# A change to a kernel

A Trainium2 kernel in raw Bass. Each change is traced through the code before it is run; then its result is given, and at the end why.

## The inputs

The reference program's inputs, by name, type and shape:

~~~text
x: float32 [32, 256, 128]
L0_tok_filt: float32 [8, 128]
L0_tok_W_k: float32 [1024, 64]
L0_tok_b_k: float32 [64]
L0_attn_Wq: float32 [64, 64]
L0_attn_bq: float32 [64]
L0_attn_Wk: float32 [64, 64]
L0_attn_bk: float32 [64]
L0_attn_Wv: float32 [64, 64]
L0_attn_bv: float32 [64]
L0_attn_Wo: float32 [64, 64]
L0_attn_bo: float32 [64]
L0_ffn_Wg: float32 [64, 8]
L0_ffn_bg: float32 [8]
L0_ffn_bias: float32 [8]
L0_ffn_W1: float32 [8, 64, 128]
L0_ffn_b1: float32 [8, 128]
L0_ffn_W2: float32 [8, 128, 64]
L0_ffn_b2: float32 [8, 64]
~~~

## The kernel

This version passes the check below. Parts that the changes do not touch are left out, as marked.

~~~python
from contextlib import ExitStack
import numpy as np
import concourse.bass as bass
from concourse import mybir
F32 = mybir.dt.float32
F32R = mybir.dt.float32r
U32 = mybir.dt.uint32
ALU = mybir.AluOpType
ACT = mybir.ActivationFunctionType
AX = mybir.AxisListType
SEQS, LEN, DIN = 32, 256, 128
TAPS, D = 8, 64
WIN = LEN - TAPS
HALF = WIN // 2
PAIR = 2
GROUPS = SEQS // PAIR
TOK = PAIR * WIN
EXPERTS, HID = 8, 128
EPAIRS = EXPERTS // 2
CHUNKS = 2 * PAIR
VCOLS = PAIR * D + 4
EPS = 1e-5
EXP_LN_SET = 6
KSCALE = D ** -0.5
HTAPS = TAPS // 2
SPAN = WIN + HTAPS
C_BTOK, C_BQ, C_BK, C_BO, C_B1, C_B2, C_FILT, C_BV = 0, 1, 2, 3, 4, 12, 16, 24
# ... lines 28 to 32 left out
def audio_tower(nc, xt, wtok, cols, const, wqk, wv, wot, rows, bdg, w1, w2, out, weights_dram):
    ctx = ExitStack()
    with ctx:
        def sb(name, shape, dt=F32):
            return ctx.enter_context(nc.sbuf_tensor(name, shape, dt))
        def bank(name):
            return ctx.enter_context(nc.psum_tensor(name, [128, 512], F32))
        def sem(name):
            return ctx.enter_context(nc.semaphore(name))
        wtok_sb = sb("wtok_sb", [128, TAPS, D])
        wconv = sb("wconv", [128, HTAPS, 2, D])
        wconv_hi = sb("wconv_hi", [128, HTAPS, 2 * D], F32R)
        wconv_lo = sb("wconv_lo", [128, HTAPS, 2 * D], F32R)
# ... lines 46 to 58 stand in the diff
        wval = sb("wval", [128, VCOLS])
        bval = sb("bval", [128, VCOLS])
        wg_sb = sb("wg_sb", [128, 2 * EXPERTS])
        w1_sb = sb("w1_sb", [128, EXPERTS, HID])
        w1_hi = sb("w1_hi", [128, EXPERTS, HID], F32R)
        w1_lo = sb("w1_lo", [128, EXPERTS, HID], F32R)
# ... lines 65 to 69 left out
        x_sb = [sb(f"x{i}", [128, PAIR, LEN]) for i in range(2)]
        x_hi = sb("x_hi", [128, PAIR, LEN], F32R)
        x_lo = sb("x_lo", [128, PAIR, LEN], F32R)
        late = sb("late", [D, PAIR, WIN])
        hsum = sb("hsum", [128, WIN])
        h = [sb(f"h{i}", [128, WIN]) for i in range(2)]
        h2 = [sb(f"h2_{i}", [128, WIN]) for i in range(2)]
        sq = [sb(f"sq{i}", [128, WIN]) for i in range(2)]
        lnv = [sb(f"lnv{i}", [128, WIN]) for i in range(2)]
# ... lines 79 to 88 stand in the diff
        nmax = sb("nmax", [128, PAIR, 2])
        psum_p = sb("psum_p", [128, PAIR, 2])
        rsum = sb("rsum", [128, PAIR, 2])
        rmask = sb("rmask", [128, PAIR, 2])
        p_sb = [sb(f"p{b}", [128, 2, WIN]) for b in range(PAIR)]
        pt_sb = [sb(f"pt{b}", [128, 2, WIN]) for b in range(PAIR)]
# ... lines 95 to 106 left out
        cw1 = sb("cw1", [128, CHUNKS, EXPERTS])
        cw2 = sb("cw2", [128, CHUNKS, EXPERTS])
        cw = sb("cw", [128, EXPERTS, CHUNKS])
        ct_sb = sb("ct_sb", [CHUNKS * EXPERTS, HALF])
        cb = sb("cb", [128, EPAIRS, TOK])
# ... lines 112 to 118 stand in the diff
        bank_b = bank("bank_b")
        par_conv = sem("par_conv")
        par_const = sem("par_const")
        par_attn = sem("par_attn")
        par_moe = sem("par_moe")
# ... lines 124 to 126 left out
        set_dve = sem("set_dve")
# ... lines 128 to 143 left out
        xn2_ready = sem("xn2_ready")
        thi = sem("thi")
        tlo = sem("tlo")
        xhi = sem("xhi")
        xlo = sem("xlo")
# ... lines 149 to 155 stand in the diff
        mask_ready = sem("mask_ready")
        sc_done = sem("sc_done")
        nmax_ready = sem("nmax_ready")
        ex_ready = sem("ex_ready")
        rs_ready = sem("rs_ready")
# ... lines 161 to 167 left out
        topk = sem("topk")
# ... lines 169 to 174 left out
        l1_done = sem("l1_done")
        hid_ready = [sem("hid_even"), sem("hid_odd")]
        y_done = sem("y_done")
# ... lines 178 to 183 left out
        TOPK = 10
        def after(eng, s, value):
            if not isinstance(value, int) or value > 0:
                eng.wait_ge(s, value)
        def hold(eng, s, value):
            eng.wait_ge(s, value)
            eng.sem_inc(passed, 1)
        def after_hold(eng, s, value):
            if not isinstance(value, int) or value > 0:
                hold(eng, s, value)
        def run(iteration, eng):
# ... lines 195 to 197 left out
            iteration(1, 1, True, True, True, True, False)
            with eng.Fori(0, (GROUPS - 4) // 2) as i:
                iteration(i * 2 + 2, 0, True, True, True, True, True)
                iteration(i * 2 + 3, 1, True, True, True, True, True)
            iteration(GROUPS - 2, 0, False, True, True, True, True)
# ... lines 203 to 212 stand in the diff
                after(eng, fin_done, m)
                eng.tensor_tensor(total[:, :], acc[0][:, :], acc[1][:, :], ALU.add).then_inc(sum_ready, 1)
            else:
                eng.wait_ge(sum_ready, 3 * m + p - 1)
                eng.tensor_tensor(total[:, :], total[:, :], acc[p % 2][:, :], ALU.add).then_inc(sum_ready, 1)
        block = ctx.enter_context(nc.Block())
        @block.sync
        def _(sp):
            sp.dma_start(wtok_sb[:, :, :], wtok).then_inc(par_conv, 16)
            sp.dma_start(cst[:, :], const).then_inc(par_const, 16)
            for dst, src in ((wqk_sb[0:D, :], wqk), (wqk_sb[D:128, :], wqk), (wv_sb[:, :], wv), (wot_sb[:, :], wot),
                             (row[:, :], rows)):
                sp.dma_start(dst, src).then_inc(par_attn, 16)
            for dst, src in ((w1_sb[0:D, :, :], w1), (w1_sb[D:128, :, :], w1), (w2_sb[:, :, :], w2),
                             (wg_sb[:, :], bdg)):
                sp.dma_start(dst, src).then_inc(par_moe, 16)
            def store_weights(m):
                hold(sp, ct_ready, m + 1)
                for half in range(2):
                    after_hold(sp, cb_in[half], 32 * m)
                sp.dma_start(weights_dram.rearrange("e (j t) -> (e j) t", j=CHUNKS),
                             ct_sb[:, :]).then_inc(ct_stored, 16)
            def spread(m, half):
                if half == 0:
                    hold(sp, ct_stored, 16 * m + 16)
                    after_hold(sp, acc_ready, 4 * m)
                for s in range(2):
                    src = weights_dram.rearrange("(p s) t -> s p t", s=2)[s:s + 1, 2 * half:2 * half + 2, :]
                    sp.dma_start(cb[s * D:s * D + D, 2 * half:2 * half + 2, :],
                                 src.to_broadcast([D, 2, TOK])).then_inc(cb_in[half], 16)
            def iteration(t, odd, d_, c_, n_, m_, f_):
                d, c, m, f = t + 2, t + 1, t - 1, t - 2
                if d_:
                    after_hold(sp, xh_ready, d - 1)
                    after_hold(sp, xl_ready, d - 1)
                    if not (isinstance(t, int) and d == 0):
                        sp.dma_start(x_sb[odd][:, :, :], xt[d]).then_inc(x_in[odd], 16)
                if m_:
                    store_weights(m)
                if f_:
                    hold(sp, out_ready, f + 1)
                    sp.dma_start(out[f], h2[odd][:, :]).then_inc(o_out[odd], 16)
# ... lines 255 to 263 stand in the diff
        @block.gpsimd
        def _(pool):
            pool.memset(eps[:, :], EPS).then_inc(set_pool, 1)
            def scale(n, b):
                pool.wait_ge(rm_ready, 2 * n + b + 1)
                pool.tensor_tensor(p_sb[b][0:HALF, :, :], p_sb[b][0:HALF, :, :],
                                   rmask[0:HALF, b, :].unsqueeze(2).to_broadcast([HALF, 2, WIN]),
                                   ALU.mult).then_inc(p_ready, 1)
            def iteration(t, odd, d_, c_, n_, m_, f_):
                d, n, m, f = t + 2, t, t - 1, t - 2
                if f_:
                    add(pool, f, 2)
                if n_:
                    scale(n, 0)
                    scale(n, 1)
                if d_:
                    pool.wait_ge(xh_ready, d + 1)
                    pool.tensor_tensor(x_lo[:, :, :], x_sb[odd][:, :, :], x_hi[:, :, :].bitcast(F32),
                                       ALU.subtract).then_inc(xl_ready, 1)
                if m_:
                    add(pool, m, 1)
            run(iteration, pool)
        @block.scalar
        def _(act):
# ... lines 288 to 290 left out
            act.dma_start(col[:, :], cols).then_inc(par_conv, 16)
            act.dma_start(x_sb[0][:, :, :], xt[0]).then_inc(x_in[0], 16)
            def exps(n, b):
                act.wait_ge(nmax_ready, 2 * n + b + 1)
                after(act, pt_done, 2 * n + b - 1)
                after(act, rs_ready, 2 * n + b - 1)
                for i in range(2):
                    last = act.activation(p_sb[b][0:HALF, i, :], bank_s[b][0:HALF, i * WIN:(i + 1) * WIN], ACT.Exp,
                                          bias=nmax[0:HALF, b, i:i + 1], accum_out=psum_p[0:HALF, b, i:i + 1])
                last.then_inc(ex_ready, 1)
            def relu(m, e):
# ... lines 302 to 308 stand in the diff
                after(act, var[which], g)
                act.activation(sq[which][:, :], src[:, 0:WIN], ACT.Square).then_inc(sqr[which], 1)
            def rsqrt(g, which, src, used):
                act.wait_ge(var[which], g + 1)
                act.activation(lnv[which][:, :], src[:, WIN:2 * WIN], ACT.Ln, bias=eps[:, :]).then_inc(lnd[which], 1)
# ... lines 314 to 322 stand in the diff
                act.activation(pt_sb[b][0:HALF, :, :], bank_s[b][0:HALF, 0:TOK].rearrange("p (a b) -> p a b", a=2),
                               ACT.Copy).then_inc(pt_ready, 1)
            def later_taps(c):
                act.wait_ge(conv_done, c + 1)
                after(act, hsum_ready, c)
                act.activation(late[:, :, :],
                               bank_a[D:128, 0:PAIR * SPAN].rearrange("p (a b) -> p a b", a=PAIR)[:, :, HTAPS:SPAN],
# ... lines 330 to 339 stand in the diff
                d, c, n, m = t + 2, t + 1, t, t - 1
                if m_:
                    relu(m, 1)
                if n_:
                    exps(n, 1)
                if m_:
                    relu(m, 2)
                    relu(m, 3)
                if c_:
                    rsqrt(c, 0, bank_b, xn_ready)
                if d_:
                    act.wait_ge(x_in[odd], 8 * (d - odd) + 16)
                    after(act, conv_done, d)
                    act.activation(x_hi[:, :, :], x_sb[odd][:, :, :], ACT.Copy).then_inc(xh_ready, 1)
# ... lines 354 to 360 stand in the diff
                if m_:
                    relu(m, 4)
                if c_:
                    high_queries_keys(c)
                if n_:
                    square(n, 1, bank_s[0])
                if m_:
                    relu(m, 5)
                if n_:
                    rsqrt(n, 1, bank_s[0], xn2_ready)
                if d_:
                    later_taps(d)
# ... lines 373 to 379 stand in the diff
                    act.wait_ge(hsum_ready, d + 1)
                    after(act, h2_ready, d - 1)
                    act.activation(h[odd][:, :], hsum[:, :], ACT.Relu).then_inc(h_ready, 1)
                if m_:
                    relu(m, 7)
                if n_:
                    act.wait_ge(dlt_ready, n + 1)
                    act.activation(eg[0:HALF, :], dlt[0:HALF, :], ACT.Exp).then_inc(eg_ready, 1)
                    relu(n, 0)
                if d_:
                    square(d, 0, bank_b)
                if c_:
                    exps(c, 0)
            run(iteration, act)
        @block.vector
        def _(dve):
            dve.memset(warm[:, :], 0.0).then_inc(warm_ready, 1)
            dve.wait_ge(par_conv, 16 * N_CONV)
            dve.tensor_tensor(wconv[:, :, :, :], wtok_sb[:, :, :].rearrange("p (s f) k -> p f s k", s=2),
                              col[:, C_FILT:C_FILT + TAPS].rearrange("p (s f) -> p f s", s=2).unsqueeze(3)
                              .to_broadcast([128, HTAPS, 2, D]), ALU.mult).then_inc(set_conv, 1)
            dve.wait_ge(set_conv, 1)
            wide_w = wconv[:, :, :, :].rearrange("p f s k -> p f (s k)")
            dve.tensor_copy(wconv_hi[:, :, :], wide_w).then_inc(set_conv, 1)
            dve.wait_ge(set_conv, 2)
            dve.tensor_tensor(wconv_lo[:, :, :], wide_w, wconv_hi[:, :, :].bitcast(F32),
# ... lines 406 to 421 stand in the diff
                    dve.tensor_copy(wval[rows_j, 130 + j:131 + j], wqk_sb[rows_j, D:D + 1])
                dve.tensor_tensor(gbias[:, :], row[:, R_BG:R_BG + 32], row[:, R_BIAS:R_BIAS + 32], ALU.add)
                dve.tensor_copy(bval[:, PAIR * D:VCOLS], row[:, R_QK0:R_QK0 + 4]).then_inc(set_dve, 1)
            def value_weights():
                dve.wait_ge(set_pe, 1)
                for b in range(PAIR):
                    rows_b = slice(b * D, b * D + D)
                    dve.tensor_copy(wval[rows_b, b * D:b * D + D], bank_y[0][rows_b, 0:D])
                    last = dve.tensor_copy(bval[:, b * D:b * D + D], bank_y[0][:, D:2 * D])
                last.then_inc(set_dve, 1)
# ... lines 432 to 446 stand in the diff
                after(dve, sum_ready, 3 * m + (-1, 0, 1, 1)[p])
                dve.scalar_tensor_tensor(out=acc[p % 2][:, :], in0=bank_y[p % 2][:, 0:TOK],
# ... lines 449 to 455 stand in the diff
            def recip(n, b):
                dve.wait_ge(ex_ready, 2 * n + b + 1)
                after(dve, p_ready, 2 * n + b - 1)
                dve.reciprocal(rsum[0:HALF, b, :], psum_p[0:HALF, b, :]).then_inc(rs_ready, 1)
                dve.wait_ge(rs_ready, 2 * n + b + 1)
                dve.wait_ge(mask_ready, n + 1)
                dve.tensor_tensor(rmask[0:HALF, b, :], rsum[0:HALF, b, :], mask[0:HALF, :, b],
                                  ALU.mult).then_inc(rm_ready, 1)
            T = slice(0, HALF)
            def by_chunk(a):
                return a.rearrange("p (a b) -> p a b", a=CHUNKS)
            def wide(a):
                return a.unsqueeze(2).to_broadcast([HALF, CHUNKS, EXPERTS])
            def seen(m, k):
                dve.wait_ge(topk, TOPK * m + k)
            def logits(m):
                dve.wait_ge(gate_done, m + 1)
                dve.tensor_tensor(lg[T, :, :].rearrange("p (b i) e -> p i b e", b=PAIR),
                                  bank_s[0][T, 0:CHUNKS * EXPERTS].rearrange("p (i b e) -> p i b e", i=2, b=PAIR),
                                  gbias[T, :].rearrange("p (i b e) -> p i b e", i=2, b=PAIR), ALU.add).then_inc(topk, 1)
            def largest(m):
                hold(dve, topk, TOPK * m + 1)
                for j in range(CHUNKS):
                    last = dve.max(top[T, j, :], lg[T, j, :])
                last.then_inc(topk, 1)
            def difference(m):
                seen(m, 2)
                dve.tensor_tensor(dlt[T, :], top[T, :, 1], top[T, :, 0], ALU.subtract).then_inc(dlt_ready, 1)
            def indices(m):
                for j in range(CHUNKS):
                    last = dve.max_index(topi[T, j, :], top[T, j, :], lg[T, j, :])
                last.then_inc(topk, 1)
            def denominator(m):
                seen(m, 3)
                dve.tensor_copy(topf[T, :, :], topi[T, :, 0:2]).then_inc(topk, 1)
                dve.wait_ge(eg_ready, m + 1)
                dve.tensor_scalar(den[T, :], eg[T, :], 1.0, None, ALU.add).then_inc(topk, 1)
            def one_hot(m):
                iota = by_chunk(row[T, R_IOTA:R_IOTA + 32])
                seen(m, 5)
                dve.reciprocal(gw1[T, :], den[T, :]).then_inc(topk, 1)
                dve.tensor_tensor(oh1[T, :, :], iota, wide(topf[T, :, 0]), ALU.is_equal)
                dve.tensor_tensor(oh2[T, :, :], iota, wide(topf[T, :, 1]), ALU.is_equal).then_inc(topk, 1)
            def weights(m):
                seen(m, 6)
                dve.tensor_tensor(gw2[T, :], eg[T, :], gw1[T, :], ALU.mult).then_inc(topk, 1)
                seen(m, 7)
                dve.tensor_tensor(cw1[T, :, :], oh1[T, :, :], wide(gw1[T, :]), ALU.mult)
            def second_weight(m):
                seen(m, 8)
                dve.tensor_tensor(cw2[T, :, :], oh2[T, :, :], wide(gw2[T, :]), ALU.mult).then_inc(topk, 1)
            def both_weights(m):
                seen(m, 9)
                after(dve, ct_done, m)
                dve.tensor_tensor(cw[T, :, :].rearrange("p e j -> p j e"), cw1[T, :, :], cw2[T, :, :],
                                  ALU.add).then_inc(topk, 1)
            def both_taps(c):
                dve.wait_ge(late_ready, c + 1)
                after(dve, h_ready, c)
                for b in range(PAIR):
                    last = dve.tensor_tensor(hsum[b * D:b * D + D, :], bank_a[0:D, b * SPAN:b * SPAN + WIN],
                                             late[:, b, :], ALU.add)
                last.then_inc(hsum_ready, 1)
            def keep_weights(m):
                dve.wait_ge(ct_done, m + 1)
                after(dve, ct_stored, 16 * m)
                dve.tensor_copy(ct_sb[:, :], bank_a[0:CHUNKS * EXPERTS, WIN:WIN + HALF]).then_inc(ct_ready, 1)
            def normalise(c):
                dve.wait_ge(rsd[0], c + 1)
                after(dve, v_done, c)
                after(dve, tlo, c)
                dve.tensor_tensor(xn[:, :], bank_b[:, 0:WIN], rstd[0][:, :], ALU.mult).then_inc(xn_ready, 1)
            def normalise_2(n):
                dve.wait_ge(rsd[1], n + 1)
                after(dve, gate_done, n)
                after(dve, xlo, n)
                dve.tensor_tensor(xn2[:, :], bank_s[0][:, 0:WIN], rstd[1][:, :], ALU.mult).then_inc(xn2_ready, 1)
            def keep_values(c):
                dve.wait_ge(v_done, c + 1)
                after(dve, pv_done, c)
                dve.tensor_tensor(v_sb[0:HALF, :, :],
                                  bank_s[1][0:HALF, 0:2 * VCOLS].rearrange("p (a b) -> p a b", a=2),
# ... lines 538 to 551 stand in the diff
                dve.tensor_scalar(kmask[0:HALF, :, :], v_sb[0:HALF, :, 130:132], 0.0, None,
                                  ALU.not_equal).then_inc(kmask_ready, 1)
                dve.wait_ge(kmask_ready, c + 1)
                dve.scalar_tensor_tensor(out=mask[0:HALF, :, :], in0=v_sb[0:HALF, :, 128:130], scalar=0.0,
                                         in1=kmask[0:HALF, :, :], op0=ALU.not_equal,
                                         op1=ALU.mult).then_inc(mask_ready, 1)
            def iteration(t, odd, d_, c_, n_, m_, f_):
# ... lines 559 to 561 left out
                if m_:
                    keep_weights(m)
                if f_:
                    add(dve, f, 3)
                if n_:
                    recip(n, 1)
                if c_:
                    normalise(c)
                if f_:
                    dve.wait_ge(fin_done, f + 1)
# ... lines 572 to 578 stand in the diff
                    dve.wait_ge(pv_done, n + 1)
                    after(dve, o_out[odd], 8 * (n - odd))
                    dve.scalar_tensor_tensor(out=h2[odd][:, :], in0=bank_s[0][:, 0:WIN], scalar=col[:, C_BO:C_BO + 1],
                                             in1=h[odd][:, :], op0=ALU.add, op1=ALU.add).then_inc(h2_ready, 1)
                if c_:
# ... lines 584 to 587 left out
                if m_:
                    weigh(m, 0)
                    weigh(m, 1)
                if c_:
                    keep_values(c)
                if n_:
                    normalise_2(n)
                if c_:
                    masks(c)
                if d_:
                    both_taps(d)
                    if isinstance(t, int) and d == 0:
                        attention_parameters()
# ... lines 601 to 607 stand in the diff
                if c_:
                    rowmax(c, 0)
                if n_:
                    denominator(n)
                if m_:
                    weigh(m, 2)
                if n_:
                    one_hot(n)
                if c_:
                    rowmax(c, 1)
                if n_:
                    weights(n)
                    second_weight(n)
                if c_:
                    recip(c, 0)
                if n_:
# ... lines 624 to 626 left out
        def _(pe):
            def bounded(groups):
                return min(groups, GROUPS) if isinstance(groups, int) else groups
            def conv(c, steps):
                passes = [(w, x, j) for w, x in ((wconv_hi, x_hi), (wconv_lo, x_hi), (wconv_hi, x_lo))
                          for j in range(HTAPS)]
                for k in steps:
                    w, x, j = passes[k]
                    if k == 0:
                        pe.wait_ge(xh_ready, c + 1)
                        after(pe, hsum_ready, c)
                        after(pe, ct_ready, c - 2)
                        after(pe, out_ready, c - 3)
                    if isinstance(c, int) and c == 0 and k == HTAPS:
                        pe.wait_ge(set_conv, 3)
                    if k == 2 * HTAPS:
                        pe.wait_ge(xl_ready, c + 1)
                    last = pe.matmul(bank_a[:, 0:PAIR * SPAN].rearrange("p (a b) -> p a b", a=PAIR), w[:, j, :],
# ... lines 645 to 662 stand in the diff
                for j in range(2):
                    for i in range(2):
                        at = j * WIN + i * HALF
                        last = pe.transpose(bank_s[b][0:HALF, at:at + HALF],
                                            p_sb[b][0:HALF, i, j * HALF:(j + 1) * HALF], ident[0:HALF, 0:HALF])
                last.then_inc(pt_done, 1)
            def turn_weights(m):
                pe.wait_ge(topk, TOPK * m + TOPK)
                pe.wait_ge(hsum_ready, bounded(m + 3))
                if isinstance(m, int) and m + 2 >= GROUPS:
                    pe.wait_ge(ct_ready, m)
                pe.transpose(bank_a[0:CHUNKS * EXPERTS, WIN:WIN + HALF], cw[0:HALF, :, :].rearrange("p e j -> p (e j)"),
                             ident[0:HALF, 0:HALF]).then_inc(ct_done, 1)
            def hidden(m, par, e):
                if e == 0:
# ... lines 678 to 686 stand in the diff
                after(pe, acc_ready, 4 * m + p - 1)
                for s in range(2):
                    last = pe.matmul(bank_y[p % 2][s * D:s * D + D, 0:TOK], w2_sb[:, 2 * p + s, :],
                                     hid[2 * (p % 2) + s][:, :], start=True, stop=True)
                last.then_inc(y_done, 1)
            def centre(g, which, dst, src):
                pe.matmul(dst[:, 0:WIN], center, src[:, :], start=True, stop=True).then_inc(cen[which], 1)
            def variance(g, which, dst):
                pe.wait_ge(sqr[which], g + 1)
# ... lines 696 to 708 stand in the diff
                pe.wait_ge(hsum_ready, bounded(f + 4))
                pe.wait_ge(ct_ready, bounded(f + 2))
                if isinstance(f, int) and f + 3 >= GROUPS:
                    pe.wait_ge(out_ready, f)
                for b in range(PAIR):
                    last = pe.matmul(bank_a[b * D:b * D + D, 0:WIN], fold, total[:, b * WIN:(b + 1) * WIN],
                                     start=True, stop=True)
                last.then_inc(fin_done, 1)
            def first_centre(c, par):
# ... lines 718 to 720 left out
                after(pe, qkl_ready, 2 * c)
                centre(c, 0, bank_b, h[par])
            def attend(n):
                pe.wait_ge(pt_ready, 2 * n + 2)
                for j in range(2):
                    for b in range(PAIR):
                        last = pe.matmul(bank_s[0][b * D:b * D + D, 0:WIN], v_sb[0:HALF, j, b * D:b * D + D],
                                         pt_sb[b][0:HALF, j, :], start=(j == 0), stop=(j == 1))
                last.then_inc(pv_done, 1)
# ... lines 730 to 740 stand in the diff
                    last = pe.matmul(bank_s[1][0:HALF, i * VCOLS:(i + 1) * VCOLS], xn[:, i * HALF:(i + 1) * HALF],
                                     wval[:, :], start=True, stop=True)
                last.then_inc(v_done, 1)
            def iteration(t, odd, d_, c_, n_, m_, f_):
                d, c, n, m, f = t + 2, t + 1, t, t - 1, t - 2
# ... lines 746 to 753 stand in the diff
                    expert_out(f, 3)
                if c_:
                    variance(c, 0, bank_b)
                if m_:
                    hidden(m, even, 2)
                    hidden(m, even, 3)
                    turn_weights(m)
                    expert_out(m, 0)
                if n_:
                    turn_p(n, 0)
                if f_:
                    fold_halves(f)
                if m_:
                    expert_out(m, 1)
                if n_:
                    turn_p(n, 1)
                if m_:
                    hidden(m, even, 4)
                if d_:
                    conv(d, range(0, 2))
                if c_:
                    if isinstance(t, int) and c == 0:
                        parameter_products()
                    queries_keys(c)
                if n_:
                    attend(n)
                if d_:
                    conv(d, range(2, 4))
                if m_:
                    hidden(m, even, 5)
                if d_:
                    conv(d, range(4, 6))
                if n_:
                    pe.wait_ge(h2_ready, n + 1)
                    centre(n, 1, bank_s[0], h2[odd])
                if d_:
                    conv(d, range(6, 10))
                if n_:
                    variance(n, 1, bank_s[0])
                if c_:
                    values(c)
                if d_:
                    conv(d, range(10, 12))
                if m_:
                    hidden(m, even, 6)
                    hidden(m, even, 7)
                if n_:
# ... lines 801 to 807 stand in the diff
                    last.then_inc(gate_done, 1)
# ... lines 809 to 815 stand in the diff
def constants():
    half = np.arange(128) // D
    same = (half[:, None] == half[None, :]).astype(np.float32)
    eye = np.eye(128, dtype=np.float32)
# ... lines 820 to 824 left out
def kernel(x, L0_tok_filt, L0_tok_W_k, L0_tok_b_k, L0_attn_Wq, L0_attn_bq, L0_attn_Wk, L0_attn_bk, L0_attn_Wv,
# ... lines 826 to 846 left out
    arrays = {
        "xt": a["x"].reshape(GROUPS, PAIR, LEN, DIN).transpose(0, 3, 1, 2),
# ... lines 849 to 862 left out
    out = nc.dram_tensor("out", [GROUPS, 128, WIN], F32, kind="ExternalOutput").ap()
    weights_dram = nc.dram_tensor("weights", [EXPERTS, TOK], F32).ap()
    audio_tower(nc, *aps, out, weights_dram)
    r = run_bass_kernel_spmd(nc, [arrays], core_ids=[0])
    return r.results[0]["out"].reshape(SEQS, D, WIN).transpose(0, 2, 1)
~~~

## The check

Each version is built for the chip and then run in the instruction-level simulator with its race detector on. The run must end, and the outputs must be finite and agree with the reference within bounds. A version can fail by a data race, a semaphore race, a deadlock, NaN or inf, wrong values, a read of memory that it has not written, or a refusal by the build. The simulator fills memory that was never written with NaN and refuses most reads of bytes that still belong to an earlier tile. The race detector takes semaphore waits and drains, with what follows from them, as order. Queue order serves between TensorE's matmuls and transposes, except in the row-tile case below; on another engine it does not order a compute instruction's write after an earlier compute instruction's read, whatever the distance. It also counts as data races, when nothing orders them, two engines on one PSUM bank and 32-partition quadrant, reads included; two matmuls from different row tiles of one tiling mode into one bank and quadrant; and two Pool instructions in which different Q7 cores both read or both write the same 16 partitions, the cores being counted from each operand's start partition. A wait on an engine's compute instruction covers its earlier compute instructions. Most reads of SBUF or PSUM bytes last written under another tensor's name are refused, padding included.

## Change 1, to the kernel above

~~~diff
--- before.py
+++ after.py
@@ -46,13 +46,13 @@
         col = sb("col", [128, NCOLS])
         row = sb("row", [128, NROWS])
         cst = sb("cst", [128, NCONST])
-        bqk = sb("bqk", [128, 1])
+        bks = sb("bks", [128, 1])
         eps = sb("eps", [128, 1])
         warm = sb("warm", [128, 128])
         wqk_sb = sb("wqk_sb", [128, 2 * D])
-        wqk_s = sb("wqk_s", [128, 2 * D])
-        wqk_hi = sb("wqk_hi", [128, 2 * D], F32R)
-        wqk_lo = sb("wqk_lo", [128, 2 * D], F32R)
+        wqk_d = sb("wqk_d", [128, 2, 128])
+        wqk_hi = sb("wqk_hi", [128, 2, 128], F32R)
+        wqk_lo = sb("wqk_lo", [128, 2, 128], F32R)
         wv_sb = sb("wv_sb", [D, D])
         wot_sb = sb("wot_sb", [D, D])
         bv_wide = sb("bv_wide", [D, 128])
@@ -79,10 +79,14 @@
         rstd = [sb(f"rstd{i}", [128, WIN]) for i in range(2)]
         xn = sb("xn", [128, WIN])
         xn2 = sb("xn2", [128, WIN])
-        ts = sb("ts", [128, TOK], F32R)
-        xs = [sb(f"xs{i}", [128, TOK], F32R) for i in range(2)]
-        qs = sb("qs", [128, TOK], F32R)
-        kk = sb("kk", [128, 2, TOK], F32R)
+        xn_hi = sb("xn_hi", [128, WIN], F32R)
+        xn_lo = sb("xn_lo", [128, WIN], F32R)
+        xs_hi = [sb(f"xs_hi{i}", [128, WIN], F32R) for i in range(2)]
+        xs_lo = [sb(f"xs_lo{i}", [128, WIN], F32R) for i in range(2)]
+        q_hi = sb("q_hi", [128, WIN], F32R)
+        q_lo = sb("q_lo", [128, WIN], F32R)
+        k_hi = sb("k_hi", [128, WIN], F32R)
+        k_lo = sb("k_lo", [128, WIN], F32R)
         v_sb = sb("v_sb", [128, 2, VCOLS])
         kmask = sb("kmask", [128, 2, PAIR])
         mask = sb("mask", [128, 2, PAIR])
@@ -112,7 +116,7 @@
         hid = [sb(f"hid{i}", [128, TOK]) for i in range(4)]
         acc = [sb(f"acc{i}", [128, TOK]) for i in range(2)]
         total = sb("total", [128, TOK])
-        bank_h = [bank("bank_h0"), bank("bank_h1")]
+        bank_h = ctx.enter_context(nc.psum_tensor("bank_h", [128, PAIR, 512], F32))
         bank_y = [bank("bank_y0"), bank("bank_y1")]
         bank_s = [bank("bank_s0"), bank("bank_s1")]
         bank_a = bank("bank_a")
@@ -149,7 +153,6 @@
         qk_done = sem("qk_done")
         qkh_ready = sem("qkh_ready")
         qkl_ready = sem("qkl_ready")
-        k_copied = sem("k_copied")
         v_done = sem("v_done")
         v_ready = sem("v_ready")
         kmask_ready = sem("kmask_ready")
@@ -203,10 +206,10 @@
             iteration(GROUPS - 1, 1, False, False, True, True, True)
             iteration(GROUPS, 0, False, False, False, True, True)
             iteration(GROUPS + 1, 1, False, False, False, False, True)
-        def low_parts(eng, dst, src):
-            eng.tensor_tensor(dst[D:128, 0:WIN], src[0:D, :], dst[0:D, 0:WIN].bitcast(F32), ALU.subtract)
-            return eng.tensor_tensor(dst[0:D, WIN:TOK], src[D:128, :], dst[D:128, WIN:TOK].bitcast(F32),
-                                     ALU.subtract)
+        def of_seq(b):
+            return slice(b * D, b * D + D)
+        def hidden_cols(e):
+            return slice((e % 2) * WIN, (e % 2) * WIN + WIN)
         def add(eng, m, p):
             eng.wait_ge(acc_ready, 4 * m + p + 1)
             if p == 1:
@@ -255,9 +258,6 @@
                 if m_:
                     spread(m, 0)
                     spread(m, 1)
-                if c_:
-                    hold(sp, qkl_ready, 2 * c + 2)
-                    sp.dma_start(kk[0:D, :, :].bitcast(F32), kk[D:128, :, :].bitcast(F32)).then_inc(k_copied, 16)
             run(iteration, sp)
             for i in range(2):
                 sp.wait_ge(o_out[i], 16 * GROUPS // 2)
@@ -302,7 +302,8 @@
                 p, s = e // 2, e % 2
                 act.wait_ge(l1_done, 8 * m + e + 1)
                 after(act, y_done, 4 * m + p - 1)
-                act.activation(hid[2 * (p % 2) + s][:, :], bank_h[s][:, 0:TOK], ACT.Relu,
+                act.activation(hid[2 * (p % 2) + s][:, :].rearrange("p (b t) -> p b t", b=PAIR),
+                               bank_h[:, :, hidden_cols(e)], ACT.Relu,
                                bias=col[:, C_B1 + e:C_B1 + e + 1]).then_inc(hid_ready[s], 1)
             def square(g, which, src):
                 act.wait_ge(cen[which], g + 1)
@@ -314,9 +315,6 @@
                 act.wait_ge(lnd[which], g + 1)
                 after(act, used, g)
                 act.activation(rstd[which][:, :], lnv[which][:, :], ACT.Exp, scale=-0.5).then_inc(rsd[which], 1)
-            def high_parts(dst, src):
-                act.activation(dst[0:D, 0:WIN], src[0:D, :], ACT.Copy)
-                return act.activation(dst[D:128, WIN:TOK], src[D:128, :], ACT.Copy)
             def turned(n, b):
                 act.wait_ge(pt_done, 2 * n + b + 1)
                 after(act, pv_done, n)
@@ -330,10 +328,10 @@
                                ACT.Identity, bias=col[D:128, C_BTOK:C_BTOK + 1]).then_inc(late_ready, 1)
             def high_queries_keys(c):
                 act.wait_ge(qk_done, c + 1)
-                after(act, sc_done, 2 * c)
-                act.activation(qs[0:D, :], bank_b[0:D, 0:TOK], ACT.Identity, bias=bqk[0:D, :])
-                act.activation(kk[D:128, 0, :], bank_b[D:128, 0:TOK], ACT.Identity,
-                               bias=bqk[D:128, :]).then_inc(qkh_ready, 1)
+                after(act, sc_done, c)
+                act.activation(q_hi[:, :], bank_b[:, 0:WIN], ACT.Identity,
+                               bias=col[:, C_BQ:C_BQ + 1]).then_inc(qkh_ready, 1)
+                act.activation(k_hi[:, :], bank_b[:, WIN:TOK], ACT.Identity, bias=bks[:, :]).then_inc(qkh_ready, 1)
             act.wait_ge(par_conv, 16 * N_CONV)
             act.wait_ge(set_pool, 1)
             def iteration(t, odd, d_, c_, n_, m_, f_):
@@ -354,7 +352,7 @@
                 if c_:
                     act.wait_ge(xn_ready, c + 1)
                     after(act, qk_done, c)
-                    high_parts(ts, xn).then_inc(thi, 1)
+                    act.activation(xn_hi[:, :], xn[:, :], ACT.Copy).then_inc(thi, 1)
                 if n_:
                     turned(n, 0)
                     turned(n, 1)
@@ -373,7 +371,7 @@
                 if n_:
                     act.wait_ge(xn2_ready, n + 1)
                     after(act, l1_done, 8 * (n - 1))
-                    high_parts(xs[odd], xn2).then_inc(xhi, 1)
+                    act.activation(xs_hi[odd][:, :], xn2[:, :], ACT.Copy).then_inc(xhi, 1)
                 if m_:
                     relu(m, 6)
                 if d_:
@@ -406,16 +404,20 @@
                               ALU.subtract).then_inc(set_conv, 1)
             def attention_parameters():
                 dve.wait_ge(par_attn, 16 * N_ATTN)
-                dve.tensor_copy(bqk[0:D, :], col[0:D, C_BQ:C_BQ + 1])
-                dve.tensor_scalar(bqk[D:128, :], col[D:128, C_BK:C_BK + 1], KSCALE, None, ALU.mult)
+                dve.tensor_scalar(bks[:, :], col[:, C_BK:C_BK + 1], KSCALE, None, ALU.mult)
+                dve.memset(wqk_d[:, :, :], 0.0).then_inc(set_dve, 1)
+                dve.wait_ge(set_dve, 1)
                 dve.tensor_copy(bv_wide[:, :], col[0:D, C_BV:C_BV + 1].to_broadcast([D, 128]))
-                dve.tensor_copy(wqk_s[:, 0:D], wqk_sb[:, 0:D])
-                dve.tensor_scalar(wqk_s[:, D:], wqk_sb[:, D:], KSCALE, None, ALU.mult).then_inc(set_dve, 1)
-                dve.wait_ge(set_dve, 1)
-                dve.tensor_copy(wqk_hi[:, :], wqk_s[:, :])
+                for b in range(PAIR):
+                    dve.tensor_copy(wqk_d[of_seq(b), 0, of_seq(b)], wqk_sb[of_seq(b), 0:D])
+                    last = dve.tensor_scalar(wqk_d[of_seq(b), 1, of_seq(b)], wqk_sb[of_seq(b), D:], KSCALE, None,
+                                             ALU.mult)
+                last.then_inc(set_dve, 1)
+                dve.wait_ge(set_dve, 2)
+                dve.tensor_copy(wqk_hi[:, :, :], wqk_d[:, :, :])
                 dve.memset(wval[:, :], 0.0).then_inc(set_dve, 1)
-                dve.wait_ge(set_dve, 2)
-                dve.tensor_tensor(wqk_lo[:, :], wqk_s[:, :], wqk_hi[:, :].bitcast(F32), ALU.subtract)
+                dve.wait_ge(set_dve, 3)
+                dve.tensor_tensor(wqk_lo[:, :, :], wqk_d[:, :, :], wqk_hi[:, :, :].bitcast(F32), ALU.subtract)
                 for j in range(2):
                     rows_j = slice(j * D, j * D + D)
                     dve.tensor_copy(wval[rows_j, 128 + j:129 + j], wqk_sb[rows_j, 0:1])
@@ -432,15 +434,9 @@
             def expert_parameters():
                 dve.wait_ge(par_moe, 16 * N_MOE)
                 dve.tensor_copy(w1_hi[:, :, :], w1_sb[:, :, :]).then_inc(set_dve, 1)
-                dve.wait_ge(set_dve, 5)
+                dve.wait_ge(set_dve, 6)
                 dve.tensor_tensor(w1_lo[:, :, :], w1_sb[:, :, :], w1_hi[:, :, :].bitcast(F32),
                                   ALU.subtract).then_inc(set_dve, 1)
-            def relu(m, e):
-                p, s = e // 2, e % 2
-                dve.wait_ge(l1_done, 8 * m + e + 1)
-                after(dve, y_done, 4 * m + p - 1)
-                dve.tensor_scalar(hid[2 * (p % 2) + s][:, :], bank_h[s][:, 0:TOK],
-                                  col[:, C_B1 + e:C_B1 + e + 1], 0.0, ALU.add, ALU.max).then_inc(hid_ready[s], 1)
             def weigh(m, p):
                 dve.wait_ge(y_done, 4 * m + p + 1)
                 dve.wait_ge(cb_in[p // 2], 32 * m + 32)
@@ -449,7 +445,7 @@
                                          scalar=col[:, C_B2 + p:C_B2 + p + 1], in1=cb[:, p, :], op0=ALU.add,
                                          op1=ALU.mult).then_inc(acc_ready, 1)
             def rowmax(n, b):
-                dve.wait_ge(sc_done, 2 * n + b + 1)
+                dve.wait_ge(sc_done, n + 1)
                 after(dve, ex_ready, 2 * n + b - 1)
                 dve.tensor_reduce(nmax[0:HALF, b, :], bank_s[b][0:HALF, 0:TOK].rearrange("p (a b) -> p a b", a=2),
                                   AX.X, ALU.max, negate=True).then_inc(nmax_ready, 1)
@@ -538,14 +534,14 @@
                                   bval[0:HALF, :].unsqueeze(1).to_broadcast([HALF, 2, VCOLS]),
                                   ALU.add).then_inc(v_ready, 1)
             def low_queries(c):
-                dve.wait_ge(qkh_ready, c + 1)
-                dve.scalar_tensor_tensor(out=qs[D:128, :], in0=bank_b[0:D, 0:TOK], scalar=bqk[0:D, :],
-                                         in1=qs[0:D, :].bitcast(F32), op0=ALU.add,
+                dve.wait_ge(qkh_ready, 2 * c + 1)
+                dve.scalar_tensor_tensor(out=q_lo[:, :], in0=bank_b[:, 0:WIN], scalar=col[:, C_BQ:C_BQ + 1],
+                                         in1=q_hi[:, :].bitcast(F32), op0=ALU.add,
                                          op1=ALU.subtract).then_inc(qkl_ready, 1)
             def low_keys(c):
-                dve.wait_ge(qkh_ready, c + 1)
-                dve.scalar_tensor_tensor(out=kk[D:128, 1, :], in0=bank_b[D:128, 0:TOK], scalar=bqk[D:128, :],
-                                         in1=kk[D:128, 0, :].bitcast(F32), op0=ALU.add,
+                dve.wait_ge(qkh_ready, 2 * c + 2)
+                dve.scalar_tensor_tensor(out=k_lo[:, :], in0=bank_b[:, WIN:TOK], scalar=bks[:, :],
+                                         in1=k_hi[:, :].bitcast(F32), op0=ALU.add,
                                          op1=ALU.subtract).then_inc(qkl_ready, 1)
             def masks(c):
                 dve.wait_ge(v_ready, c + 1)
@@ -572,7 +568,8 @@
                     dve.tensor_tensor(h2[odd][:, :], bank_a[:, 0:WIN], h2[odd][:, :], ALU.add).then_inc(out_ready, 1)
                 if c_:
                     dve.wait_ge(thi, c + 1)
-                    low_parts(dve, ts, xn).then_inc(tlo, 1)
+                    dve.tensor_tensor(xn_lo[:, :], xn[:, :], xn_hi[:, :].bitcast(F32),
+                                      ALU.subtract).then_inc(tlo, 1)
                     if isinstance(t, int) and c == 0:
                         value_weights()
                 if n_:
@@ -601,7 +598,8 @@
                 if n_:
                     logits(n)
                     dve.wait_ge(xhi, n + 1)
-                    low_parts(dve, xs[odd], xn2).then_inc(xlo, 1)
+                    dve.tensor_tensor(xs_lo[odd][:, :], xn2[:, :], xs_hi[odd][:, :].bitcast(F32),
+                                      ALU.subtract).then_inc(xlo, 1)
                     largest(n)
                     difference(n)
                     indices(n)
@@ -645,18 +643,17 @@
                                      x[:, :, j:j + SPAN], start=(k == 0), stop=(k == len(passes) - 1))
                 if len(passes) - 1 in steps:
                     last.then_inc(conv_done, 1)
-            def scores(n, b):
-                pe.wait_ge(k_copied, 16 * n + 16)
+            def scores(n):
                 pe.wait_ge(qkl_ready, 2 * n + 2)
-                if b == 0:
-                    after(pe, topk, TOPK * (n - 1) + 1)
-                else:
-                    pe.wait_ge(v_ready, n + 1)
+                pe.wait_ge(v_ready, n + 1)
+                after(pe, topk, TOPK * (n - 1) + 1)
+                parts = ((q_hi, k_hi), (q_hi, k_lo), (q_lo, k_hi))
                 for i in range(2):
-                    for part in range(2):
-                        last = pe.matmul(bank_s[b][0:HALF, i * WIN:(i + 1) * WIN],
-                                         qs[:, b * WIN + i * HALF:b * WIN + (i + 1) * HALF],
-                                         kk[:, part, b * WIN:(b + 1) * WIN], start=(part == 0), stop=(part == 1))
+                    for k, (q, key) in enumerate(parts):
+                        for b in range(PAIR):
+                            last = pe.matmul(bank_s[b][0:HALF, i * WIN:(i + 1) * WIN],
+                                             q[of_seq(b), i * HALF:(i + 1) * HALF], key[of_seq(b), :],
+                                             start=(k == 0), stop=(k == len(parts) - 1))
                 last.then_inc(sc_done, 1)
             def turn_p(n, b):
                 pe.wait_ge(p_ready, 2 * n + b + 1)
@@ -678,9 +675,12 @@
                     pe.wait_ge(xhi, m + 1)
                     pe.wait_ge(xlo, m + 1)
                 after(pe, hid_ready[e % 2], 4 * m + e // 2)
-                pe.matmul(bank_h[e % 2][:, 0:TOK], w1_hi[:, e, :], xs[par][:, :], start=True, stop=False)
-                pe.matmul(bank_h[e % 2][:, 0:TOK], w1_lo[:, e, :], xs[par][:, :], start=False,
-                          stop=True).then_inc(l1_done, 1)
+                parts = ((w1_hi, xs_hi), (w1_hi, xs_lo), (w1_lo, xs_hi))
+                for k, (w, xp) in enumerate(parts):
+                    for b in range(PAIR):
+                        last = pe.matmul(bank_h[:, b, hidden_cols(e)], w[of_seq(b), e, :], xp[par][of_seq(b), :],
+                                         start=(k == 0), stop=(k == len(parts) - 1))
+                last.then_inc(l1_done, 1)
             def expert_out(m, p):
                 pe.wait_ge(hid_ready[0], 4 * m + p + 1)
                 pe.wait_ge(hid_ready[1], 4 * m + p + 1)
@@ -696,13 +696,13 @@
                 pe.matmul(dst[:, WIN:2 * WIN], meanof, sq[which][:, :], start=True, stop=True).then_inc(var[which], 1)
             def parameter_products():
                 pe.wait_ge(par_attn, 16 * N_ATTN)
-                pe.wait_ge(set_dve, 3)
+                pe.wait_ge(set_dve, 4)
                 for b in range(PAIR):
                     pe.matmul(bank_y[0][b * D:b * D + D, 0:D], wv_sb[:, :], wot_sb[:, :], start=True, stop=True)
                 pe.matmul(bank_y[0][:, D:2 * D], bv_wide[:, :], wot_sb[:, :], start=True, stop=True).then_inc(set_pe, 1)
             pe.wait_ge(warm_ready, 1)
             for _ in range(WARMUP):
-                pe.matmul(bank_h[0][:, 0:128], warm[:, :], warm[:, :], start=True, stop=True)
+                pe.matmul(bank_h[:, 0, 0:128], warm[:, :], warm[:, :], start=True, stop=True)
             pe.wait_ge(set_conv, 2)
             def fold_halves(f):
                 pe.wait_ge(sum_ready, 3 * f + 3)
@@ -730,11 +730,15 @@
             def queries_keys(c):
                 pe.wait_ge(thi, c + 1)
                 pe.wait_ge(tlo, c + 1)
-                pe.matmul(bank_b[:, 0:TOK], wqk_hi[:, :], ts[:, :], start=True, stop=False)
-                pe.matmul(bank_b[:, 0:TOK], wqk_lo[:, :], ts[:, :], start=False, stop=True).then_inc(qk_done, 1)
+                parts = ((wqk_hi, xn_hi), (wqk_lo, xn_hi), (wqk_hi, xn_lo))
+                for which in range(2):
+                    for k, (w, xp) in enumerate(parts):
+                        last = pe.matmul(bank_b[:, which * WIN:(which + 1) * WIN], w[:, which, :], xp[:, :],
+                                         start=(k == 0), stop=(k == len(parts) - 1))
+                last.then_inc(qk_done, 1)
             def values(c):
                 if isinstance(c, int) and c == 0:
-                    pe.wait_ge(set_dve, 4)
+                    pe.wait_ge(set_dve, 5)
                 pe.wait_ge(xn_ready, c + 1)
                 after(pe, pt_ready, 2 * c)
                 for i in range(2):
@@ -746,8 +750,6 @@
                 even = 1 - odd
                 if c_:
                     first_centre(c, even)
-                if n_:
-                    scores(n, 1)
                 if m_:
                     hidden(m, even, 1)
                 if f_:
@@ -801,7 +803,7 @@
                     pe.wait_ge(xn2_ready, n + 1)
                     if isinstance(t, int) and n == 0:
                         pe.wait_ge(par_moe, 16 * N_MOE)
-                        pe.wait_ge(set_dve, 6)
+                        pe.wait_ge(set_dve, 7)
                     for i in range(2):
                         last = pe.matmul(bank_s[0][0:HALF, i * 16:i * 16 + 16], xn2[:, i * HALF:(i + 1) * HALF],
                                          wg_sb[:, :], start=True, stop=True)
@@ -809,7 +811,7 @@
                 if m_:
                     expert_out(m, 2)
                 if c_:
-                    scores(c, 0)
+                    scores(c)
                 if n_:
                     hidden(n, odd, 0)
             run(iteration, pe)
~~~

### Trace

1. Hunks in order.
- Parameters: `bqk` becomes `bks`; `wqk_s` becomes `wqk_d` [128,2,128]; `wqk_hi`/`wqk_lo` widen.
- `ts`, `xs`, `qs`, `kk` give way to ten [128,WIN] tiles: `xn_*`, `xs_*`, `q_*`, `k_*`.
- `bank_h`: two one-bank tensors become one [128,2,512] tensor.
- `k_copied` goes, with its SP DMA, hold and wait.
- `low_parts` goes; `of_seq` and `hidden_cols` come.
- ACT `relu` reads `bank_h[:, :, hidden_cols(e)]`; `high_parts` goes; `high_queries_keys` increments `qkh_ready` twice.
- DVE: `attention_parameters` is rewritten, `set_dve` is renumbered, the DVE `relu` goes, `rowmax` waits `sc_done` at n+1, and `low_queries`/`low_keys` have new waits.
- PE: `scores(n)` serves both sequences, `hidden` issues six matmuls, `queries_keys` six; `scores(n, 1)` leaves the iteration start.

2. Space. WIN = 248. The old stream tiles took 6 × 1984 = 11904 bytes per partition (`kk` counts twice) and the new ones take 10 × 992 = 9920. The three wqk tiles grow from 3 × 512 to 3 × 1024, that is +1536. The net is −448 bytes. PSUM: 2 + 2 + 2 + 1 + 1 = 8 banks, as before. No shortage.

3. `set_dve` count. The `wqk_d` memset gives 1, the last diagonal `tensor_scalar` 2, the `wval` memset 3, the `bval` copy 4, `value_weights` 5, `w1_hi` 6, `w1_lo` 7. The waits are 1, 2, 3 in `attention_parameters`, 4 in `parameter_products`, 5 in `values`, 6 before `w1_lo`, 7 before the gate. `wqk_lo` reads `wqk_hi` after `set_dve` 3, whose instruction follows the `wqk_hi` copy. The counts agree. The memset writes the off-diagonal blocks of `wqk_d`, so no unwritten byte is read.

4. Row tiles. `hidden` multiplies `w[of_seq(b), e, :]` with `xp[par][of_seq(b), :]`: K = 64, starting at partition 0 for b=0 and 64 for b=1. Do two row tiles meet in one bank? Output `bank_h[:, b, ...]` puts b=0 in its first bank and b=1 in its second, since 512 fp32 fill 2 KiB. `scores` writes `bank_s[b]`, also one bank per row tile. Each accumulation chain in a bank ends before the next `start=True` there: in `hidden` k runs 0, 1, 2 per bank, and in `scores` i is the outer loop. The clearing of bits over the bank therefore cuts no open group. Closed.

5. Arithmetic. `scores` sums hi·hi, hi·lo, lo·hi per sequence; `queries_keys` uses block-diagonal weights, so each sequence stays in its own 64 partitions; `hidden` sums the same three products. `q_lo` = (bank_b + bias) − `q_hi`, and `k_lo` likewise with `bks`, which holds the scaled bias. The values come out right if the order holds.

6. Slot reuse of the new SBUF tiles. `xn_hi` waits `qk_done` c, and `xn_lo` follows `thi` c+1, so both stay behind the previous products. `xs_hi[odd]` waits `l1_done` 8(n−1), which covers group n−2, the last user of that slot; `xs_lo[odd]` follows `xhi`. `q_hi` waits `sc_done` c, meaning `scores` of groups up to c−1; the low tiles follow `qkh_ready`. Closed.

7. Progress. `scores(c)` ends PE's iteration and waits `v_ready` c+1, `qkl_ready` 2c+2 and `topk` 10n+1. `keep_values(c)` and `logits(n)` stand on DVE before `rowmax(c, 0)`, and their producers `values(c)` and the gate stand earlier on PE. Where `low_queries` and `low_keys` are called is left out. No printed wait forms a cycle. With `k_copied` gone no reader of `kk` remains.

8. `bank_h` between PE and ACT. Question: does anything keep `hidden(m, e+1)` off the banks that `relu(m, e)` reads? Earlier, `bank_h[e % 2]` gave even and odd experts different banks. Now expert e occupies columns 0:248 or 248:496 of both banks, and `relu` reads `bank_h[:, :, hidden_cols(e)]`, again both banks. PE's guard is still `after(pe, hid_ready[e % 2], 4 * m + e // 2)`, which counts the expert of the same parity.

9. A middle trip, m = 3. PE issues `hidden(m, even, 2)` and then `hidden(m, even, 3)` with nothing between. `hidden` of e=2 waits `hid_ready[0]` ≥ 13, which is `relu(3, 0)`, and ends by raising `l1_done` to 27. `hidden` of e=3 waits `hid_ready[1]` ≥ 13, which is `relu(3, 1)`. `relu(3, 2)` waits `l1_done` ≥ 27 and `y_done` ≥ 12, and raises `hid_ready[0]` to 14. The e=3 matmuls do not wait for 14; `hid_ready[0]` ≥ 14 is first asked by `hidden` of e=4 or by `expert_out(m, 1)`, both after e=3 on PE. Conversely, `relu(3, 2)` does not wait for `l1_done` 28. So ACT reads columns 0:248 of both banks while PE may write columns 248:496 of the same banks, on all four quadrants.

10. Could another wait order that pair? ACT issues `relu(m, 2)` and `relu(m, 3)` back to back, and only the latter needs `l1_done` 28. PE between e=2 and e=3 waits only on `hid_ready[1]`, which `relu(m, 1)` satisfies before `exps(n, 1)` and `relu(m, 2)` run on ACT. The `e == 0` waits of `hidden` do not apply. Nothing orders them. The first trip with m = 0 has the same shape: `hid_ready[1]` ≥ 1 for e=3 and `l1_done` ≥ 3 for `relu(0, 2)`. The pair 6 and 7 repeats it, with `hidden(m, even, 6)` directly followed by 7. The Trainium skill's PSUM page says disjoint columns do not help: TensorE writing one bank × quadrant while ScalarE reads it is a collision, to be guarded by bank × quadrant and not by address. The check counts it as a data race.

11. `bank_b` between ACT and DVE. `high_queries_keys` increments after `q_hi`, then reads `bank_b[:, WIN:TOK]` for `k_hi`. `low_queries` now waits only `qkh_ready` 2c+1 and reads `bank_b[:, 0:WIN]`. For c = 0 DVE may start at 1 while ACT's second read, which raises it to 2, is under way. Two engines reading one bank and quadrant also count as a race by the check, unless the left-out call site puts `low_keys` first. The second fault is therefore likely but not settled by the printed lines.

12. Ranking. Step 9 is settled by printed lines: the shared `bank_h` has no order between `relu(m, 2)` and `hidden(m, 3)` in any group. Step 11 may be met earlier and is the same kind. Build rules, space, values and progress show no fault. The forecast is a failure by data race, a PSUM bank conflict between TensorE and ScalarE, or between ScalarE and VectorE.

Verdict before the run: it fails with a data race (chance of passing: 4 in 100).

### Result

The version failed with a data race.

~~~text
PsumBankConflict: PSUM bank conflict (core 0): DVE READ(bank_b) and the earlier Activation READ(bank_b) both use PSUM bank 7, partitions 0-31, and nothing orders them: the earlier instruction is Activation instruction #12 and engine DVE is only synchronized with Activation instructions through #11.
Prior Instruction I-392 : ACT Activation out=[dt.float32r@k_hi_set:[[248, 128], [1, 248]]] in=[dt.float32@bank_b_set+248:[[512, 128], [1, 248]], dt.float32@bks_set:[[1, 128], [1, 1]], 1, 0] func=ActivationFunctionType.Identity  update:S[qkh_ready]++1
Current Instruction I-958 : DVE TensorScalarPtr wait:S[qkh_ready]>=1 out=[dt.float32r@q_lo_set:[[248, 128], [1, 248]]] in=[dt.float32@bank_b_set:[[512, 128], [1, 248]], dt.float32@col_set+1:[[25, 128], [1, 1]], dt.float32@q_hi_set:[[248, 128], [1, 248]]] op0=AluOpType.add reverse0=False op1=AluOpType.subtract reverse1=False apply_transpose=False is_tensor_scalar_addr=False is_scalar_tensor_tensor=True is_tensor_tensor_scan=False negate_second_output=False  update:S[qkl_ready]++1
~~~

## Trying a fix

Step 11 found this pair: I-392 is ACT's `k_hi` read of `bank_b`, and I-958 is `low_queries`, released at `qkh_ready` 1 by the `q_hi` increment instead of 2. Steps 8 to 10 found the `bank_h` pair, which needs `hidden` to wait for the preceding expert's `relu`.

~~~diff
--- before.py
+++ after.py
@@ -535,5 +535,5 @@
                                   ALU.add).then_inc(v_ready, 1)
             def low_queries(c):
-                dve.wait_ge(qkh_ready, 2 * c + 1)
+                dve.wait_ge(qkh_ready, 2 * c + 2)
                 dve.scalar_tensor_tensor(out=q_lo[:, :], in0=bank_b[:, 0:WIN], scalar=col[:, C_BQ:C_BQ + 1],
                                          in1=q_hi[:, :].bitcast(F32), op0=ALU.add,
@@ -675,5 +675,5 @@
                     pe.wait_ge(xhi, m + 1)
                     pe.wait_ge(xlo, m + 1)
-                after(pe, hid_ready[e % 2], 4 * m + e // 2)
+                after(pe, hid_ready[1 - e % 2], 4 * m + (e + 1) // 2)
                 parts = ((w1_hi, xs_hi), (w1_hi, xs_lo), (w1_lo, xs_hi))
                 for k, (w, xp) in enumerate(parts):
~~~

At 2c+2 both ACT reads of `bank_b` are over. For e=3 PE now asks `hid_ready[0]` at 4m+2, which is `relu(m, 2)`; for e=4 it asks `hid_ready[1]` at 4m+2, `relu(m, 3)`. ACT's order covers the older expert. The new risk is a deadlock, but the work printed before each awaited `relu` is fed by earlier PE steps. A hidden third fault remains possible. Chance of passing: 87 in 100.

The patched version passed the check.

The pass confirms that the two patched waits together leave no conflict, deadlock or wrong value that the check finds; the patched version was not run on a chip. No run tested the `hid_ready` line alone, so its need rests on the printed order. The patch cures both pairs and keeps the change. It gives up `low_queries` overlapping the `k_hi` activation and `hidden` of one expert overlapping the `relu` of the preceding one.

## Why change 1 failed

The check's rule decides both pairs: two engines on one PSUM bank and 32-partition quadrant conflict, reads included, and disjoint columns do not help.

Before the change ACT and DVE read `bank_b` too, but a single `qkh_ready` increment, on the last activation, stood behind both DVE waits. Even and odd experts had separate `bank_h` tensors, so a guard of the same parity was enough.

A chip would be harmed if the reads overlap: the Trainium skill's PSUM page reports that ScalarE and VectorE reads of one bank and quadrant raise `PSUM_COLLISION` and mostly return wrong data.

The trace in hindsight. The forecast was right. Step 12 ranked the reported pair second, behind `bank_h`. Step 7 is wrong on one detail: `scores(c)` does not end PE's iteration, since `hidden(n, odd, 0)` follows it; the forecast does not rest on that. Step 11 left open the order of `low_queries` and `low_keys`, because their call site is left out; the message settles that, since DVE's read had only the first count behind it. The `bank_h` fault was never reported by a run, but the printed guards bear it out: for m = 3, `hidden` of expert 3 waits `hid_ready[1]` >= 13, which `relu(3, 2)` does not raise. Step 7 rested partly on left-out lines.

To carry over. When one completion count is split into two so that a consumer may start earlier, check whether the producer's second instruction still touches the same PSUM bank and quadrant; disjoint columns and read-only access do not make the overlap safe. When buffers that had separate banks come to share them, recount the guards that relied on the separation.
